# A change to a kernel

A Trainium2 kernel in Tile for eight cores. Each change is traced through the code before it is run; then its result is given, and at the end why.

## The inputs

From the reference program:

~~~python
kernel_name = 'mk_seq_preln_d1_jaxref_r4_c3c013'
~~~

The reference program's inputs, by name, type and shape, before any split over the cores:

~~~text
L0_attn_x: bfloat16 [4, 2048, 512]
L0_attn_time_maa_k: bfloat16 [1, 1, 512]
L0_attn_time_maa_v: bfloat16 [1, 1, 512]
L0_attn_time_maa_r: bfloat16 [1, 1, 512]
L0_attn_time_maa_g: bfloat16 [1, 1, 512]
L0_attn_time_decay: bfloat16 [32, 1]
L0_attn_time_faaaa: bfloat16 [32, 1]
L0_attn_Wr: bfloat16 [512, 512]
L0_attn_Wk: bfloat16 [512, 512]
L0_attn_Wv: bfloat16 [512, 512]
L0_attn_Wg: bfloat16 [512, 512]
L0_attn_Wo: bfloat16 [512, 512]
L0_attn_gamma: bfloat16 [512]
L0_attn_beta: bfloat16 [512]
L0_ffn_W0: bfloat16 [2048, 512]
L0_ffn_bias0: bfloat16 [2048]
L0_ffn_W1: bfloat16 [512, 2048]
L0_ffn_bias1: bfloat16 [512]
~~~

## The kernel

This version passes the check below.

~~~python
from concourse import mybir, bass
BF = mybir.dt.bfloat16
F32 = mybir.dt.float32
I32 = mybir.dt.int32
ALU = mybir.AluOpType
ACT = mybir.ActivationFunctionType
AX = mybir.AxisListType
P = 128
C = 512
NB = 4
NT = 8
H = 32
NF = 16
EPS_LN = 1e-5
EPS_GN = 1e-5 * 144
def input_shard_spec():
    return {}
def kernel(tc, ins, outs):
    nc = tc.nc
    ins = {k: v[tuple(slice(None) for _ in v.shape)] for k, v in ins.items()}
    outs = [o[tuple(slice(None) for _ in o.shape)] for o in outs]
    out = outs[0]
    V, S, G, PE = nc.vector, nc.scalar, nc.gpsimd, nc.tensor
    from contextlib import ExitStack
    with ExitStack() as es:
        sb = es.enter_context(tc.sbuf_pool(name="sb", bufs=1))
        wk = es.enter_context(tc.sbuf_pool(name="wk", bufs=2))
        ps = es.enter_context(tc.psum_pool(name="ps", bufs=1))
        dr = es.enter_context(tc.tile_pool(name="dr", bufs=1, space=bass.MemoryType.DRAM))
        es.enter_context(tc.manual_schedule(engines={mybir.EngineType.Pool}))
        es_early = ExitStack()
        ea = es_early.enter_context(tc.sbuf_pool(name="ea", bufs=1))
        tpb = ps.tile([P, 512], F32, name="tpb")
        half = [0]
        def pmm(name, tag="mm", dt=F32):
            if tag == "tp":
                half[0] ^= 1
                t = tpb[:, 256 * half[0]:256 * half[0] + 256]
                return t if dt == F32 else t.bitcast(dt)
            n = 512 * (1 if dt == F32 else 2)
            return ps.tile([P, n], dt, name=name, tag=tag, bufs={"mm": 3, "sc": 2, "y": 2}[tag])
        def x4(name):
            return ea.tile([P, NB, 512], BF, name=name, tag="x4", bufs=4)
        pid_s = nc.sync.partition_id()
        xf = ins["L0_attn_x"].flatten_outer_dims()
        x = sb.tile([P, NT, C], BF, name="x")
        xh = ea.tile([1, C], BF, name="xh")
        for q in range(4):
            src = xf[bass.ds(pid_s * 1024 + q * 256, 256), :].rearrange("(t p) c -> p t c", p=P)
            nc.sync.dma_start(x[:, 2 * q:2 * q + 2, :], src)
            if q == 0:
                nc.sync.dma_start(xh[:], xf[bass.ds((pid_s * 1024 + 8191) % 8192, 1), :])
        def wT_load(pool, name, nb_out, nb_in):
            t = pool.tile([P, nb_in, nb_out * P], BF, name="wT_" + name)
            nc.sync.dma_start_transpose(t[:], ins[name])
            return t
        td = ins["L0_attn_time_decay"].flatten()
        tdm = ea.tile([8, NB], BF, name="tdm")
        nc.gpsimd.dma_start(tdm[:], td.rearrange("(b h) -> h b", h=8))
        tdu = ea.tile([P, 2, H], BF, name="tdu")
        nc.gpsimd.dma_start(tdu[:, 0, :], td.partition_broadcast(P))
        nc.gpsimd.dma_start(tdu[:, 1, :], ins["L0_attn_time_faaaa"].flatten().partition_broadcast(P))
        vr = ea.tile([16, P], BF, name="vr")
        vr2 = ea.tile([24, P], BF, name="vr2")
        for i, n in enumerate(["time_maa_k", "time_maa_v", "time_maa_r", "time_maa_g"]):
            nc.scalar.dma_start(vr[4 * i:4 * i + 4, :], ins["L0_attn_" + n].flatten().rearrange("(b p) -> b p", p=P))
        wv_nat = x4("wv_nat")
        nc.scalar.dma_start(wv_nat[:], ins["L0_attn_Wv"].rearrange("(o p) c -> p o c", p=P))
        wkT = wT_load(ea, "L0_attn_Wk", 4, 4)
        wrT = wT_load(ea, "L0_attn_Wr", 4, 4)
        wgT = wT_load(ea, "L0_attn_Wg", 4, 4)
        woT = wT_load(sb, "L0_attn_Wo", 4, 4)
        w0T = wT_load(sb, "L0_ffn_W0", NF, 4)
        w1T = wT_load(sb, "L0_ffn_W1", 4, NF)
        first = ExitStack()
        first.enter_context(tc.manual_schedule(engines={mybir.EngineType.PE, mybir.EngineType.Activation, mybir.EngineType.DVE}))
        warm = sb.tile([P, 256], BF, name="warm")
        V.memset(warm[:], 0.5)
        ident = sb.tile([P, P], BF, name="ident")
        V.memset(ident[:], 1.0)
        blk = sb.tile([P, 8, 16], BF, name="blk")
        V.memset(blk[:], 1.0)
        sel = ea.tile([8, P], BF, name="sel")
        V.memset(sel[:], 1.0)
        It = ea.tile([P, 64], BF, name="It")
        V.memset(It[:], 1.0)
        alt = ea.tile([P, 4, 2], F32, name="alt")
        V.memset(alt[:, :, 0:1], 0.0)
        V.memset(alt[:, :, 1:2], 1.0)
        G.affine_select(out=ident[:], in_=ident[:], pattern=[[1, P]], compare_op=ALU.is_equal, fill=0.0, base=0, channel_multiplier=-1)
        G.affine_select(out=blk[:], in_=blk[:], pattern=[[-16, 8], [0, 16]], compare_op=ALU.is_ge, fill=0.0, base=0, channel_multiplier=1)
        G.affine_select(out=blk[:], in_=blk[:], pattern=[[16, 8], [0, 16]], compare_op=ALU.is_ge, fill=0.0, base=15, channel_multiplier=-1)
        G.affine_select(out=sel[:], in_=sel[:], pattern=[[1, P]], compare_op=ALU.is_ge, fill=0.0, base=0, channel_multiplier=-16)
        G.affine_select(out=sel[:], in_=sel[:], pattern=[[-1, P]], compare_op=ALU.is_ge, fill=0.0, base=15, channel_multiplier=16)
        pid_v = nc.vector.partition_id()
        hm = sb.tile([P, 1], F32, name="hm")
        V.tensor_copy(hm[:], alt[:].rearrange("p a b -> p (a b)")[:, bass.ds(pid_v, 1)])
        hmb = ea.tile([1, 1], BF, name="hmb")
        V.tensor_copy(hmb[:], hm[0:1, :])
        cen = ea.tile([P, P], BF, name="cen")
        V.scalar_tensor_tensor(cen[:], blk[:].rearrange("p a b -> p (a b)"), -1.0 / 16, ident[:], ALU.mult, ALU.add)
        par = sb.tile([P, 2], F32, name="par")
        V.tensor_reduce(par[:], blk[:, :, 0:1].rearrange("p (g two) o -> p two (g o)", two=2), AX.X, ALU.add)
        e63 = ea.tile([P, 1], F32, name="e63")
        c64 = ea.tile([P, 17], F32, name="c64")
        ci = ea.tile([P, 64], F32, name="ci")
        Et = ea.tile([P, 64], F32, name="Et")
        for q in range(2):
            r = slice(64 * q, 64 * q + 64)
            G.iota(e63[r, :], [[0, 1]], base=63, channel_multiplier=-1, allow_small_or_imprecise_dtypes=True)
            G.iota(Et[r, :], [[1, 64]], base=-1, channel_multiplier=-1, allow_small_or_imprecise_dtypes=True)
            G.affine_select(out=It[r, :], in_=It[r, :], pattern=[[1, 64]], compare_op=ALU.is_equal, fill=0.0, base=0, channel_multiplier=-1)
        for q in range(2):
            r = slice(64 * q, 64 * q + 64)
            G.affine_select(out=Et[r, :], in_=Et[r, :], pattern=[[1, 64]], compare_op=ALU.is_gt, fill=1e34, base=0, channel_multiplier=-1)
        G.iota(c64[:], [[64, 17]], base=0, channel_multiplier=0, allow_small_or_imprecise_dtypes=True)
        G.iota(ci[:], [[1, 64]], base=0, channel_multiplier=0, allow_small_or_imprecise_dtypes=True)
        v = sb.tile([P, NT, C], BF, name="v")
        nc.gpsimd.dma_start(vr2[0:4, :], ins["L0_attn_gamma"].rearrange("(b p) -> b p", p=P))
        nc.gpsimd.dma_start(vr2[4:8, :], ins["L0_attn_beta"].rearrange("(b p) -> b p", p=P))
        nc.gpsimd.dma_start(vr2[8:24, :], ins["L0_ffn_bias0"].rearrange("(b p) -> b p", p=P))
        b1bc = sb.tile([P, C], BF, name="b1bc")
        nc.gpsimd.dma_start(b1bc[:], ins["L0_ffn_bias1"].partition_broadcast(P))
        def rsqrt_steps(o, var, n, scale, eps, tag):
            v = wk.tile([P, n], F32, name="rs_v" + tag, bufs=2)
            b = wk.tile([P, n], F32, name="rs_b" + tag, bufs=2)
            y = wk.tile([P, n], F32, name="rs_y" + tag, bufs=2)
            y2 = wk.tile([P, n], F32, name="rs_z" + tag, bufs=2)
            yield V.tensor_scalar(v[:], var, 0.5 * scale, 0.5 * eps, ALU.mult, ALU.add)
            yield V.tensor_scalar(y[:].bitcast(I32), v[:].bitcast(I32), -0.5, 1597463007.0 - 4194304.0, ALU.mult, ALU.add)
            for src, dst in ((y[:], y2[:]), (y2[:], o)):
                if n == 1:
                    yield V.tensor_scalar(b[:], src, src, v[:], ALU.mult, ALU.mult)
                    yield V.tensor_scalar(dst, b[:], 1.5, src, ALU.subtract, ALU.mult)
                else:
                    yield V.tensor_tensor(b[:], src, src, ALU.mult)
                    yield V.tensor_tensor(b[:], b[:], v[:], ALU.mult)
                    yield V.scalar_tensor_tensor(dst, b[:], 1.5, src, ALU.subtract, ALU.mult)
        def weave(steps, work):
            work = list(work)
            for _ in steps:
                if work:
                    work.pop(0)()
            for fn in work:
                fn()
        lwrow = ea.tile([P, H], F32, name="lwrow")
        lwP = ea.tile([P, NB], F32, name="lwP")
        kwt = ea.tile([P, H, 16], BF, name="kwt")
        w64 = sb.tile([P, 17, NB], F32, name="w64")
        rwt = sb.tile([P, NB, 64], BF, name="rwt")
        vec = sb.tile([P, 40], F32, name="vec")
        def w64_table():
            for b in range(NB):
                S.activation(w64[:, :, b], c64[:], ACT.Exp, scale=lwP[:, b:b + 1])
        def rw_table():
            for b in range(NB):
                S.activation(rwt[:, b, :], ci[:], ACT.Exp, scale=lwP[:, b:b + 1])
        def late_vectors():
            vt2 = pmm("vt2", "tp", BF)
            PE.transpose(vt2[:, 0:24], vr2[:], ident[0:24, 0:24])
            V.tensor_copy(vec[:, 16:40], vt2[:, 0:24])
        def maa(i, b):
            return vec[:, 4 * i + b:4 * i + b + 1]
        wvT = ea.tile([P, NB, C], BF, name="wvT")
        def wv_centre(b):
            t = pmm("wvp")
            for o in range(4):
                PE.matmul(t[:, o * P:(o + 1) * P], wv_nat[:, o, b * P:(b + 1) * P], cen[:], start=True, stop=True)
            S.copy(wvT[:, b, :], t[:])
        O = 8
        xT = ea.tile([P, NB, 1024 + O], BF, name="xT")
        dT = ea.tile([P, NB, 1024], BF, name="dT")
        mv = ea.tile([P, NT + 1, 2], F32, name="mv")
        rst = ea.tile([P, NT + 1], F32, name="rst")
        V.memset(mv[:, 0, :], 1.0)
        xnh = ea.tile([1, C], BF, name="xnh")
        kT = sb.tile([P, NB, 1024], BF, name="kT")
        Sall = ea.tile([P, 17, NB, 32], F32, name="Sall")
        V.memset(Sall[:, 0], 0.0)
        D = sb.tile([P, 4, 8, 64], BF, name="D")
        xkvs, kvs = {}, {}
        dparts = {}
        def decay_a(g):
            lwg = lwrow[:].rearrange("p (b g q) -> p g b q", b=4, g=4, q=2)[:, g]
            da = wk.tile([P, 4, 2, 64], F32, name="da", tag="f2k", bufs=2)
            Eb = Et[:].unsqueeze(1).unsqueeze(1).to_broadcast([P, 4, 2, 64])
            G.tensor_tensor(da[:], lwg.unsqueeze(3).to_broadcast([P, 4, 2, 64]), Eb, ALU.mult)
            dparts["a", g] = da
        def decay_b(g):
            S.activation(D[:, g], dparts["a", g][:].rearrange("p b q i -> p (b q) i"), ACT.Exp)
        def decay_u(g):
            ug = tdu[:, 1, :].rearrange("p (b g q) -> p g b q", b=4, g=4, q=2)[:, g]
            Ib = It[:].unsqueeze(1).unsqueeze(1).to_broadcast([P, 4, 2, 64])
            ud = ea.tile([P, 4, 2, 64], BF, name="ud", bufs=3)
            G.tensor_tensor(ud[:], ug.unsqueeze(3).to_broadcast([P, 4, 2, 64]), Ib, ALU.mult)
            dparts[g] = ud
        def decay_table(g):
            V.tensor_tensor(D[:, g], D[:, g], dparts[g][:].rearrange("p b q i -> p (b q) i"), ALU.add)
        def stats(i):
            st = wk.tile([P, 6], F32, name="st", bufs=4)
            V.bn_stats(st[:], x[:, i, :])
            V.bn_aggr(mv[:, 1 + i, :], st[:])
        def halo_stats():
            sth = ea.tile([1, 6], F32, name="sth")
            V.bn_stats(sth[:], xh[:])
            V.bn_aggr(mv[0:1, 0, :], sth[:])
        def inv_std(q0, q1):
            c0 = 2 * q0 + (1 if q0 else 0)
            c1 = 2 * q1 + 3
            return rsqrt_steps(rst[:, c0:c1], mv[:, c0:c1, 1], c1 - c0, 1.0, EPS_LN, "lhmn"[q0])
        tps = {}
        def ln_apply(i):
            xi = ea.tile([P, C], BF, name="xn", bufs=3)
            V.tensor_scalar(xi[:], x[:, i, :], mv[:, 1 + i, 0:1], rst[:, 1 + i:2 + i], ALU.subtract, ALU.mult)
            tps[i] = xi
        def ln_transpose(q):
            tps["t", q] = tp = pmm("xtp", "mm", BF)
            for j, i in enumerate((2 * q, 2 * q + 1)):
                for b in range(NB):
                    PE.transpose(tp[:, b * 256 + j * P:b * 256 + (j + 1) * P], tps[i][:, b * P:(b + 1) * P], ident[:])
        def ln_copy(q):
            S.copy(xT[:, :, O + q * 256:O + (q + 1) * 256], tps["t", q][:].rearrange("p (b t) -> p b t", b=NB))
        def shift_diff(q, E):
            lo, hi = q * 256, (q + 1) * 256
            E.tensor_tensor(dT[:, :, lo:hi], xT[:, :, O + lo - 1:O + hi - 1], xT[:, :, O + lo:O + hi], ALU.subtract)
        def mix_alloc(q):
            xkv = x4("xkv")
            xkvs[q] = xkv[:, :, 0:256], xkv[:, :, 256:512]
        def k_mix(q):
            lo, hi = q * 256, (q + 1) * 256
            xk = xkvs[q][0]
            return ([lambda b=b: V.tensor_scalar(xk[:, b, :], dT[:, b, lo:hi], maa(0, b), None, ALU.mult) for b in range(NB)]
                    + [lambda: V.tensor_tensor(xk, xk, xT[:, :, O + lo:O + hi], ALU.add)])
        def v_mix(q):
            lo, hi = q * 256, (q + 1) * 256
            for b in range(NB):
                S.activation(xkvs[q][1][:, b, :], dT[:, b, lo:hi], ACT.Copy, scale=maa(1, b))
        def v_add(q):
            lo, hi = q * 256, (q + 1) * 256
            xv = xkvs[q][1]
            G.tensor_tensor(xv, xv, xT[:, :, O + lo:O + hi], ALU.add)
        def k_proj(q, m):
            lo, hi = q * 256, (q + 1) * 256
            t = pmm("kp")
            for mm in range(2):
                for b in range(NB):
                    PE.matmul(t[:, mm * 256:mm * 256 + 256], wkT[:, b, (m + mm) * P:(m + mm + 1) * P], xkvs[q][0][:, b, :], start=(b == 0), stop=(b == NB - 1))
            S.copy(kT[:, m:m + 2, lo:hi], t[:].rearrange("p (m t) -> p m t", m=2))
        def v_proj(q, j):
            i = 2 * q + j
            t = pmm("vp", "sc")
            for b in range(NB):
                PE.matmul(t[:], xkvs[q][1][:, b, j * P:(j + 1) * P], wvT[:, b, :], start=(b == 0), stop=(b == NB - 1))
            S.copy(v[:, i, :], t[:])
        def kw_transpose(i):
            kvs["t", i] = tk = pmm("tk", "tp", BF)
            for b in range(NB):
                PE.transpose(tk[:, b * P:(b + 1) * P], kT[:, b, i * P:(i + 1) * P], ident[:])
        def kw_scale(i):
            kw = wk.tile([P, C], BF, name="kw", bufs=3)
            V.tensor_tensor(kw[:], kvs["t", i][:, 0:C], kwt[:].rearrange("p h n -> p (h n)"), ALU.mult)
            kvs[i] = kw
        def kv_outer(q):
            kvs["kv", q] = kv = [pmm("kv", "y") for _ in range(2)]
            for j in range(2):
                i = 2 * q + j
                for p in range(16):
                    b, g = p // 4, p % 4
                    for h in range(2):
                        r = slice(64 * h, 64 * h + 64)
                        PE.matmul(kv[h][32 * g:32 * g + 32, j * 128 + b * 32:j * 128 + b * 32 + 32], kvs[i][r, 32 * p:32 * p + 32],
                                  v[r, i, 32 * p:32 * p + 32], start=True, stop=True, tile_position=(64 * h, 32 * g))
        def state_steps(q):
            for j in range(2):
                for h in range(2):
                    c = 4 * q + 2 * j + h
                    yield V.tensor_tensor(Sall[:, c + 1], Sall[:, c], w64[:, 1, :].unsqueeze(2).to_broadcast([P, NB, 32]), ALU.mult)
                    yield V.tensor_tensor(Sall[:, c + 1], Sall[:, c + 1], kvs["kv", q][h][:, j * 128:(j + 1) * 128].rearrange("p (b c) -> p b c", b=4), ALU.add)
        rT = sb.tile([P, NB, 1024], BF, name="rT")
        gT = sb.tile([P, NB, 1024], BF, name="gT")
        rg = {}
        def r_mix(hf):
            lo, hi = hf * 512, (hf + 1) * 512
            rg[0, hf] = xr = x4("xr")
            add = G.tensor_tensor
            if hf == 0:
                mul = [lambda b=b: V.tensor_scalar(xr[:, b, :], dT[:, b, lo:hi], maa(2, b), None, ALU.mult) for b in range(NB)]
            else:
                mul = [lambda b=b: S.activation(xr[:, b, :], dT[:, b, lo:hi], ACT.Copy, scale=maa(2, b)) for b in range(NB)]
            return (mul
                    + [lambda: add(xr[:], xr[:], xT[:, :, O + lo:O + hi], ALU.add)])
        def g_mix(hf):
            lo, hi = hf * 512, (hf + 1) * 512
            rg[1, hf] = xg = x4("xg")
            if hf == 0:
                mul = [lambda b=b: V.tensor_scalar(xg[:, b, :], dT[:, b, lo:hi], maa(3, b), None, ALU.mult) for b in range(NB)]
            else:
                mul = [lambda b=b: S.activation(xg[:, b, :], dT[:, b, lo:hi], ACT.Copy, scale=maa(3, b)) for b in range(NB)]
            return (mul + [lambda: (G if hf else V).tensor_tensor(xg[:], xg[:], xT[:, :, O + lo:O + hi], ALU.add)])
        def run(fns):
            for fn in fns:
                fn()
        def rg_proj(k, hf, m):
            w = wgT if k else wrT
            rg["t", k, hf, m] = t = pmm("rgp")
            for b in range(NB):
                PE.matmul(t[:], w[:, b, m * P:(m + 1) * P], rg[k, hf][:, b, :], start=(b == 0), stop=(b == NB - 1))
        def rg_copy(k, hf, m):
            lo, hi = hf * 512, (hf + 1) * 512
            if k:
                S.activation(gT[:, m, lo:hi], rg["t", k, hf, m][:], ACT.Silu)
            else:
                S.copy(rT[:, m, lo:hi], rg["t", k, hf, m][:])
        wps = pmm("wps", "y")
        def warm_up(n):
            for _ in range(n):
                PE.matmul(wps[:, 0:256], warm[:, 0:P], warm[:], start=True, stop=True)
        warm_up(26)
        S.activation(lwrow[:], tdu[:, 0, :], ACT.Exp)
        lp = pmm("lp", "tp")
        PE.matmul(lp[:, 0:NB], sel[:], tdm[:], start=True, stop=True)
        S.activation(lwP[:], lp[:, 0:NB], ACT.Exp)
        stats(0)
        stats(1)
        halo_stats()
        weave(inv_std(0, 0), [lambda: V.tensor_scalar(lwrow[:], lwrow[:], 1e4, 1e-30, ALU.min, ALU.max),
                              lambda: V.tensor_scalar(lwrow[:], lwrow[:], -1.0, None, ALU.mult),
                              lambda: V.tensor_scalar(lwP[:], lwP[:], 1e4, -1.0, ALU.min, ALU.mult)])
        decay_a(0)
        decay_a(1)
        for b in range(3):
            wv_centre(b)
        S.activation(kwt[:], lwrow[:].unsqueeze(2).to_broadcast([P, H, 16]), ACT.Exp, scale=e63[:])
        ln_apply(0)
        ln_apply(1)
        V.tensor_scalar(xnh[:], xh[:], mv[0:1, 0, 0:1], rst[0:1, 0:1], ALU.subtract, ALU.mult)
        ln_transpose(0)
        hp = pmm("hp", "tp")
        for b in range(NB):
            PE.matmul(hp[:, b:b + 1], xnh[0:1, b * P:(b + 1) * P], hmb[0:1, 0:1], start=True, stop=True)
        ln_copy(0)
        wv_centre(3)
        vt = pmm("vt", "tp", BF)
        PE.transpose(vt[:, 0:16], vr[:], ident[0:16, 0:16])
        warm_up(28)
        decay_b(0)
        decay_b(1)
        decay_u(0)
        decay_u(1)
        decay_a(2)
        decay_a(3)
        stats(2)
        stats(3)
        V.tensor_copy(xT[:, :, O - 1:O], hp[:, 0:NB].unsqueeze(2))
        V.tensor_copy(vec[:, 0:16], vt[:, 0:16])
        mix_alloc(0)
        weave(inv_std(1, 1), [lambda: shift_diff(0, V)] + k_mix(0))
        v_mix(0)
        v_add(0)
        decay_u(2)
        ln_apply(2)
        ln_apply(3)
        k_proj(0, 0)
        ln_transpose(1)
        ln_copy(1)
        k_proj(0, 2)
        stats(4)
        stats(5)
        mix_alloc(1)
        weave(inv_std(2, 2), [lambda: shift_diff(1, V)] + k_mix(1))
        v_mix(1)
        v_add(1)
        v_proj(0, 0)
        v_proj(0, 1)
        ln_apply(4)
        ln_apply(5)
        stats(6)
        stats(7)
        kw_transpose(0)
        kw_transpose(1)
        kw_scale(0)
        kw_scale(1)
        w64_table()
        k_proj(1, 0)
        ln_transpose(2)
        ln_copy(2)
        k_proj(1, 2)
        mix_alloc(2)
        weave(inv_std(3, 3), [lambda: shift_diff(2, V)] + k_mix(2))
        v_mix(2)
        v_add(2)
        v_proj(1, 0)
        v_proj(1, 1)
        kw_transpose(2)
        kw_transpose(3)
        kv_outer(0)
        weave(state_steps(0), [lambda: ln_apply(6), lambda: ln_apply(7), lambda: kw_scale(2), lambda: kw_scale(3), lambda: decay_table(0)])
        decay_u(3)
        k_proj(2, 0)
        ln_transpose(3)
        ln_copy(3)
        k_proj(2, 2)
        mix_alloc(3)
        run([lambda: shift_diff(3, V)] + k_mix(3))
        v_mix(3)
        v_add(3)
        kv_outer(1)
        v_proj(2, 0)
        v_proj(2, 1)
        decay_b(2)
        decay_b(3)
        kw_transpose(4)
        kw_transpose(5)
        xr0 = r_mix(0)
        weave(state_steps(1), xr0[:2] + [lambda: kw_scale(4), lambda: kw_scale(5)] + xr0[2:])
        k_proj(3, 0)
        k_proj(3, 2)
        kv_outer(2)
        rw_table()
        weave(state_steps(2), [lambda g=g: decay_table(g) for g in (1, 2, 3)])
        v_proj(3, 0)
        v_proj(3, 1)
        kw_transpose(6)
        kw_transpose(7)
        kw_scale(6)
        kw_scale(7)
        rg_proj(0, 0, 0)
        rg_copy(0, 0, 0)
        kv_outer(3)
        xg0 = g_mix(0)
        xg1 = g_mix(1)
        weave(state_steps(3), xg0)
        xg1[0]()
        for m in (1, 2, 3):
            rg_proj(0, 0, m)
            rg_copy(0, 0, m)
            xg1[m]()
        Sx = ea.tile([P, 9, NB * 32], BF, name="Sx")
        Sme = ea.tile([P, NB * 32], BF, name="Sme")
        V.tensor_copy(Sme[:], Sall[:, 16].rearrange("p b c -> p (b c)"))
        V.memset(Sx[:, 0], 0.0)
        late_vectors()
        with tc.collective(replica_groups=[list(range(8))], shared_outs=[Sx[:]], sems=1) as cc:
            n = cc.remote_dma_broadcast_einops(Sx[:, 1:9, :], Sme[:], remote_sem=cc.sems[0], repeat="R p f -> S p R f")
            cc.wait_inc(cc.sems[0], n, acquire=[Sx[:]])
        Sin = ea.tile([P, NB, 32], F32, name="Sin")
        sc3 = sb.tile([P, 16, NB, 32], BF, name="sc3")
        sc2s = {}
        def take_state():
            marks["Sin"] = name_of(V.tensor_scalar(Sin[:].rearrange("p b c -> p (b c)"), Sx[:].rearrange("p r f -> p (r f)")[:, bass.ds(pid_v * 128, 128)], hm[:], None, ALU.mult))
        def states_a(c, E):
            sc2s[c] = sc2 = wk.tile([P, 4, NB, 32], F32, name="sc2", tag="f2k", bufs=2)
            E.tensor_tensor(sc2[:], w64[:, c:c + 4, :].unsqueeze(3).to_broadcast([P, 4, NB, 32]),
                            Sin[:].unsqueeze(1).to_broadcast([P, 4, NB, 32]), ALU.mult)
        def states_b(c, E):
            E.tensor_tensor(sc3[:, c:c + 4], sc2s[c][:], Sall[:, c:c + 4], ALU.add)
        smask = blk[:].rearrange("p a b -> p (a b)").rearrange("p (g c) -> p g c", g=4)
        x1s, zTs = {}, {}
        marks = {}
        NOSYNC = mybir.DependencyInfo(mybir.DependencyClass.NoSync, mybir.DependencyReason.DATA)
        def name_of(inst):
            return (inst.ins if hasattr(inst, "ins") else inst).name
        def hold(inst, mark):
            if mark in marks:
                tc.add_manual_dep(inst.ins if hasattr(inst, "ins") else inst, marks[mark], NOSYNC, reason="earlier tiles first")
        def attn(i, t0, when=None):
            ts = slice(i * P, (i + 1) * P)
            L = {}
            rTi = rT[:, :, ts].rearrange("p b (q i) -> p b q i", q=2)
            out = []
            def at(key, t):
                def put(fn):
                    out.append((when[key] if when and key in when else t0 + t, fn))
                    return fn
                return put
            for s in range(2):
                @at(f"rAB{s}", -2.4 + 0.6 * s)
                def _(s=s):
                    if s == 0:
                        L["rAB"] = wk.tile([P, NB, 2, 2, 64], BF, name="rAB", bufs=2)
                    if i == 0 or i >= 3:
                        m = V.tensor_scalar(L["rAB"][:, :, :, s, :], rTi, par[:, s:s + 1], None, ALU.mult)
                    else:
                        m = S.activation(L["rAB"][:, :, :, s, :], rTi, ACT.Copy, scale=par[:, s:s + 1])
                    if i >= 4:
                        hold(m, "x2_2")
            @at("rw", -6.0)
            def _():
                L["rw"] = wk.tile([P, NB, 2, 64], BF, name="rw", bufs=2)
                m = (G if i >= 2 else V).tensor_tensor(L["rw"][:], rTi, rwt[:].unsqueeze(2).to_broadcast([P, NB, 2, 64]), ALU.mult)
            for g in range(4):
                @at(f"sc{g}", 0.5 * g if g < 2 else 0.2 + 0.6 * (g - 1))
                def _(g=g):
                    L["t", g] = t = pmm("scp", "sc")
                    for q in range(2):
                        for b in range(NB):
                            c = 2 * i + q
                            PE.matmul(t[64 * q:64 * q + 64, b * 128:(b + 1) * 128], kT[32 * g:32 * g + 32, b, c * 64:c * 64 + 64],
                                      L["rAB"][32 * g:32 * g + 32, b, q].rearrange("p a i -> p (a i)"), start=True, stop=True,
                                      tile_position=(32 * g, 64 * q))
                @at(f"m{g}", 0.6 + 0.6 * g)
                def _(g=g):
                    L[g] = a = wk.tile([P, NB, 2, 64], BF, name="attm", bufs=5)
                    m = V.tensor_tensor(a[:].rearrange("p b q i -> p (b q) i"), L["t", g][:].rearrange("p (h i) -> p h i", i=64), D[:, g], ALU.mult)
                    if i >= 4:
                        hold(m, "x2_2")
            @at("sbd", -5.5)
            def _():
                L["sbd"] = sbd = wk.tile([P, 2, NB, 4, 32], BF, name="sbd", bufs=2)
                (G if i >= 2 else V).tensor_tensor(sbd[:].rearrange("p q b g c -> p (q b) g c"),
                                sc3[:, 2 * i:2 * i + 2].rearrange("p q b c -> p (q b) c").unsqueeze(2).to_broadcast([P, 8, 4, 32]),
                                smask.unsqueeze(1).to_broadcast([P, 8, 4, 32]), ALU.mult)
            for gs, t in (((0, 1), 3.2), ((2, 3), 3.8)):
                @at(f"av{gs[0]}", t)
                def _(gs=gs):
                    if gs[0] == 0:
                        L["yp"] = pmm("yp", "y")
                    for g in gs:
                        for b in range(NB):
                            for s in range(2):
                                h = 8 * b + 2 * g + s
                                for q in range(2):
                                    r = slice(64 * q, 64 * q + 64)
                                    PE.matmul(L["yp"][r, h * 16:h * 16 + 16], L[g][r, b, s, :], v[r, i, h * 16:h * 16 + 16], start=(h == 0), stop=False,
                                              tile_position=(64 * q, 64 * q), skip_group_check=True)
            @at("inter", 4.4)
            def _():
                for b in range(NB):
                    for q in range(2):
                        PE.matmul(L["yp"][64 * q:64 * q + 64, b * P:(b + 1) * P], L["rw"][:, b, q],
                                  L["sbd"][:, q, b].rearrange("p g c -> p (g c)"), start=False, stop=True, tile_position=(0, 64 * q),
                                  skip_group_check=True)
            @at("ysq", 4.9)
            def _():
                L["ysq"] = wk.tile([P, C], F32, name="ysq", tag="f2k", bufs=2)
                S.activation(L["ysq"][:], L["yp"][:], ACT.Square)
            @at("ysb", 5.4)
            def _():
                L["ysb"] = wk.tile([P, C], BF, name="ysb", bufs=2)
                marks[f"ysb{i}"] = name_of(S.copy(L["ysb"][:], L["yp"][:]))
            @at("vs", 5.6)
            def _():
                L["vs"] = wk.tile([P, H], F32, name="vs", bufs=2)
                L["rs"] = wk.tile([P, H], F32, name="rs", bufs=2)
                V.tensor_reduce(L["vs"][:], L["ysq"][:].rearrange("p (h n) -> p h n", n=16), AX.X, ALU.add)
                L["gn"] = rsqrt_steps(L["rs"][:], L["vs"][:], H, 1.0 / 16, EPS_GN, "g")
            for k in range(8):
                at(f"gn{k}", 6.4 + 0.22 * k)(lambda: next(L["gn"]))
            @at("yn", 8.5)
            def _():
                L["yn"] = yn = wk.tile([P, C], BF, name="yn", bufs=2)
                marks[f"yn{i}"] = name_of(V.tensor_tensor(yn[:].rearrange("p (h n) -> p h n", n=16), L["ysb"][:].rearrange("p (h n) -> p h n", n=16),
                                L["rs"][:].unsqueeze(2).to_broadcast([P, H, 16]), ALU.mult))
            @at("gt", 9.2)
            def _():
                L["ty"] = ty = pmm("ty", "tp", BF)
                for b in range(NB):
                    PE.transpose(ty[:, b * P:(b + 1) * P], L["yn"][:, b * P:(b + 1) * P], ident[:])
            for b in range(NB):
                @at(f"zn{b}", 9.7 + 0.35 * b)
                def _(b=b):
                    if b == 0:
                        L["zn"] = wk.tile([P, NB, P], BF, name="zn", bufs=2)
                    S.activation(L["zn"][:, b, :], L["ty"][:, b * P:(b + 1) * P], ACT.Identity, bias=vec[:, 20 + b:21 + b], scale=vec[:, 16 + b:17 + b])
            @at("z", 11.2)
            def _():
                L["z"] = wk.tile([P, NB, P], BF, name="z", bufs=2)
                V.tensor_tensor(L["z"][:], L["zn"][:], gT[:, :, ts], ALU.mult)
            @at("op", 11.8)
            def _():
                L["o"] = o = pmm("op", "y")
                for b in range(NB):
                    PE.matmul(o[:], L["z"][:, b, :], woT[:, b, :], start=(b == 0), stop=(b == NB - 1))
            @at("x1", 13.0)
            def _():
                L["x1"] = wk.tile([P, C], BF, name="x1", bufs=2)
                V.tensor_tensor(L["x1"][:], L["o"][:], x[:, i, :], ALU.add)
            @at("st", 13.7)
            def _():
                L["st"] = wk.tile([P, 6], F32, name="st2", bufs=2)
                V.bn_stats(L["st"][:], L["x1"][:])
            @at("mv", 14.4)
            def _():
                L["mv"] = wk.tile([P, 2], F32, name="mv2", bufs=2)
                V.bn_aggr(L["mv"][:], L["st"][:])
                L["rs2"] = wk.tile([P, 1], F32, name="rs2", bufs=2)
                L["ln"] = rsqrt_steps(L["rs2"][:], L["mv"][:, 1:2], 1, 1.0, EPS_LN, "2")
            for k in range(6):
                at(f"ln{k}", 14.6 + 0.22 * k)(lambda: next(L["ln"]))
            @at("x1b", 15.5)
            def _():
                x1s[i] = wk.tile([P, C], BF, name="x1b", bufs=5)
                G.tensor_tensor(x1s[i][:], L["x1"][:], b1bc[:], ALU.add)
            @at("x2", 16.7)
            def _():
                L["x2"] = wk.tile([P, C], BF, name="x2", bufs=2)
                marks[f"x2_{i}"] = name_of(V.tensor_scalar(L["x2"][:], L["x1"][:], L["mv"][:, 0:1], L["rs2"][:], ALU.subtract, ALU.mult))
            @at("tz", 17.2)
            def _():
                zTs[i] = wk.tile([P, NB, P], BF, name="zT", bufs=3)
                L["tz"] = tz = pmm("tz", "tp", BF)
                for b in range(NB):
                    PE.transpose(tz[:, b * P:(b + 1) * P], L["x2"][:, b * P:(b + 1) * P], ident[:])
            @at("zt", 17.6)
            def _():
                marks[f"zt{i}"] = name_of(S.copy(zTs[i][:], L["tz"][:, 0:512].rearrange("p (b t) -> p b t", b=NB)))
            return out
        la, pieces, cc = None, None, None
        of = out.flatten_outer_dims().rearrange("(r t p) c -> r t p c", r=8, t=NT)
        NDR = 2
        HALF = (0, 256), (256, 512)
        cuts = {i: HALF if i >= 6 else ((0, C),) for i in range(NT)}
        parts = [(i, c0, c1) for i in range(NT) for c0, c1 in cuts[i]]
        def send(i, ot, c0, c1):
            k = parts.index((i, c0, c1))
            sem = cc.sems[k]
            n = cc.remote_dma_broadcast_einops(pieces[k][:], ot[:, c0:c1], remote_sem=sem, repeat="R p f -> S R p f" if k < NDR else "R p f -> S p R f")
            cc.wait_inc(sem, n, acquire=[pieces[k][:]])
            nc.sync.dma_start(of[:, i] if k < NDR else of[:, i, :, c0:c1].rearrange("r p c -> p r c"), pieces[k][:])
        def ffn(i):
            L = {}
            def up(f):
                if f == 0:
                    L["h"] = la.tile([P, NF, P], BF, name="hT", bufs=3)
                L["t"] = t = pmm("fp")
                for o in range(2):
                    for b in range(NB):
                        PE.matmul(t[:, o * P:(o + 1) * P], w0T[:, b, (f + o) * P:(f + o + 1) * P], zTs[i][:, b, :], start=(b == 0), stop=(b == NB - 1))
                for o in range(2):
                    S.activation(L["h"][:, f + o, :], t[:, o * P:(o + 1) * P], ACT.Gelu, bias=vec[:, 24 + f + o:25 + f + o])
            def down(f, n, c0, c1):
                if f == 0:
                    L["e", c0] = pmm("ep")
                    if c0 == 0:
                        L["ot"] = la.tile([P, C], BF, name="ot", bufs=4)
                for f in range(f, f + n):
                    PE.matmul(L["e", c0][:, c0:c1], L["h"][:, f, :], w1T[:, f, c0:c1], start=(f == 0), stop=(f == NF - 1))
                if f == NF - 1:
                    V.tensor_tensor(L["ot"][:, c0:c1], L["e", c0][:, c0:c1], x1s[i][:, c0:c1], ALU.add)
                    send(i, L["ot"], c0, c1)
            ups = [lambda f=f: up(f) for f in range(0, NF, 2)]
            n = 2 * len(cuts[i])
            return ups, [lambda f=f, c0=c0, c1=c1: down(f, n, c0, c1) for c0, c1 in cuts[i] for f in range(0, NF, n)]
        units = []
        def spread(work, t0, t1):
            for k, fn in enumerate(work):
                units.append((t0 + (t1 - t0) * k / len(work), fn))
        def chain(key, n, t0, dt=0.22):
            return {f"{key}{k}": t0 + dt * k for k in range(n)}
        first_tiles = [
            dict(rAB0=0.0, rAB1=0.3, sc0=0.6, sc1=0.7, m0=1.0, m1=1.6, sc2=2.0, sc3=2.1, m2=2.5, m3=3.1, rw=3.2, av0=4.9, av2=5.0, sbd=5.9, inter=5.95,
                 ysq=7.0, ysb=7.5, vs=7.6, **chain("gn", 8, 8.2, 0.2), yn=10.0, gt=10.9, **chain("zn", 4, 11.2, 0.3), z=12.7, op=13.2, x1=14.3,
                 st=15.0, mv=15.8, **chain("ln", 6, 16.0), x1b=15.3, x2=17.4, tz=17.8, zt=18.05),
            dict(rAB0=0.1, rAB1=0.4, sc0=3.45, sc1=3.5, m0=6.1, m1=6.6, rw=6.9, sc2=7.2, sc3=8.05, m2=10.7, m3=11.3, sbd=11.9, av0=11.95, av2=12.1,
                 inter=13.9, ysq=14.6, ysb=15.0, vs=15.7, **chain("gn", 8, 16.1), yn=17.95, gt=22.1, **chain("zn", 4, 22.6, 0.3), z=24.1, op=24.6,
                 x1=25.6, st=28.3, mv=28.6, **chain("ln", 6, 28.8), x1b=26.5, x2=30.1, tz=30.4, zt=30.6),
            dict(rAB0=8.6, rAB1=9.2, sc0=11.92, sc1=11.93, m0=12.8, m1=13.4, sc2=13.95, sc3=13.96, rw=13.0, sbd=14.0, m2=18.4, m3=19.0, av0=20.4, av2=20.8,
                 inter=22.5, ysq=24.0, ysb=24.4, vs=24.6, **chain("gn", 8, 25.3), yn=27.5, gt=28.3, **chain("zn", 4, 28.7, 0.3), z=30.2, op=30.45,
                 x1=31.7, st=32.4, mv=33.1, **chain("ln", 6, 33.3), x1b=32.0, x2=34.6, tz=35.0, zt=35.2),
            dict(rAB0=27.6, rAB1=27.7, sc0=29.5, sc1=29.55, m0=30.35, m1=30.4, sc2=30.66, sc3=30.67, rw=31.0, sbd=31.5, m2=34.7, m3=34.8, av0=35.4, av2=35.5,
                 inter=35.6)]
        for i, t0 in enumerate([0.0, 0.0, 15.7, 30.9, 39.0, 50.0, 61.0, 72.0]):
            units += attn(i, t0, first_tiles[i] if i < 4 else None)
        units += [(4.0, take_state), (4.2, lambda: states_a(0, V)), (4.8, lambda: states_b(0, V))]
        for k, t in ((1, 5.9), (2, 14.2), (3, 16.0)):
            units += [(t, lambda k=k: states_a(4 * k, G)), (t + 0.2, lambda k=k: states_b(4 * k, G))]
        units += [(0.2, xg1[4])]
        xr1 = r_mix(1)
        units += list(zip((4.3, 5.0, 5.6, 7.9, 8.3), xr1))
        for k, hf, ts in ((1, 0, (-0.2, 0.8, 2.3, 3.6)), (1, 1, (7.3, 8.1, 9.0, 11.0)), (0, 1, (13.98, 15.0, 16.2, 17.3))):
            for m, t in enumerate(ts):
                units += [(t, lambda k=k, hf=hf, m=m: rg_proj(k, hf, m)), (min(t + (1.15 if t != 11.0 else 1.5), 18.0), lambda k=k, hf=hf, m=m: rg_copy(k, hf, m))]
        gload = ea.tile([P, 1], F32, name="gload")
        units.append((13.0, lambda: S.activation(gload[:], vec[:, 0:1], ACT.Gelu)))
        ups, downs = zip(*[ffn(i) for i in range(NT)])
        spread(ups[0], 22.9, 28.75)
        spread(downs[0], 28.75, 36.5)
        spread(ups[1], 31.0, 38.0)
        for i, t0, t1 in ((2, 38.0, 49.0), (3, 49.0, 60.0), (4, 60.0, 71.0), (5, 71.0, 82.0), (6, 82.0, 93.0)):
            spread(ups[i], t0, t1)
            spread(downs[i - 1], t0 + 0.3, t1 + 0.3)
        spread(downs[6], 94.0, 98.0)
        spread(ups[7], 98.0, 102.0)
        spread(downs[7], 102.0, 106.0)
        units.sort(key=lambda u: u[0])
        cces = ExitStack()
        for t, fn in units:
            if t >= 35.3:
                first.close()
            if la is None and t >= 18.15:
                es_early.close()
                la = es.enter_context(tc.sbuf_pool(name="la", bufs=1))
                pieces = [dr.tile([8, P, C], BF, name=f"piece{i}") if i < NDR else la.tile([P, 8, c1 - c0], BF, name=f"piece{i}")
                          for i, (_, c0, c1) in enumerate(parts)]
                cc = cces.enter_context(tc.collective(replica_groups=[list(range(8))], shared_outs=[p[:] for p in pieces], sems=len(parts)))
            fn()
        cces.close()
~~~

## The check

Each version is built for the chip and then run in the instruction-level simulator with its race detector on. The run must end, and the outputs must be finite and agree with the reference within bounds. A version can fail by a data race, a semaphore race, a deadlock, NaN or inf, wrong values, a read of memory that it has not written, or a refusal by the build. The simulator fills memory that was never written with NaN and refuses most reads of bytes that still belong to an earlier tile. Tile gives a tile its slot at its first write; tiles of one tag take their slots in the order in which the code first writes them, while other ready work may be reordered; a deadlock over slots is found when the kernel is built.

## Change 1, to the kernel above

~~~diff
--- before.py
+++ after.py
@@ -292,11 +292,9 @@
         def g_mix(hf):
             lo, hi = hf * 512, (hf + 1) * 512
             rg[1, hf] = xg = x4("xg")
-            if hf == 0:
-                mul = [lambda b=b: V.tensor_scalar(xg[:, b, :], dT[:, b, lo:hi], maa(3, b), None, ALU.mult) for b in range(NB)]
-            else:
-                mul = [lambda b=b: S.activation(xg[:, b, :], dT[:, b, lo:hi], ACT.Copy, scale=maa(3, b)) for b in range(NB)]
-            return (mul + [lambda: (G if hf else V).tensor_tensor(xg[:], xg[:], xT[:, :, O + lo:O + hi], ALU.add)])
+            mul = [lambda b=b: S.activation(xg[:, b, :], dT[:, b, lo:hi], ACT.Copy, scale=maa(3, b)) for b in range(NB)]
+            cut = ((G, 0, 4),) if hf else ((G, 0, 2), (V, 2, 4))
+            return mul + [lambda E=E, a=a, z=z: E.tensor_tensor(xg[:, a:z, :], xg[:, a:z, :], xT[:, a:z, O + lo:O + hi], ALU.add) for E, a, z in cut]
         def run(fns):
             for fn in fns:
                 fn()
@@ -418,8 +416,14 @@
         kv_outer(2)
         rw_table()
         weave(state_steps(2), [lambda g=g: decay_table(g) for g in (1, 2, 3)])
+        xg0 = g_mix(0)
+        xg0[0]()
         v_proj(3, 0)
+        xg0[1]()
         v_proj(3, 1)
+        xg0[4]()
+        xg0[2]()
+        xg0[3]()
         kw_transpose(6)
         kw_transpose(7)
         kw_scale(6)
@@ -427,18 +431,18 @@
         rg_proj(0, 0, 0)
         rg_copy(0, 0, 0)
         kv_outer(3)
-        xg0 = g_mix(0)
+        xg0[5]()
+        Sx = ea.tile([P, 9, NB * 32], BF, name="Sx")
+        Sme = ea.tile([P, NB * 32], BF, name="Sme")
+        V.memset(Sx[:, 0], 0.0)
+        weave(state_steps(3), [])
         xg1 = g_mix(1)
-        weave(state_steps(3), xg0)
         xg1[0]()
         for m in (1, 2, 3):
             rg_proj(0, 0, m)
             rg_copy(0, 0, m)
             xg1[m]()
-        Sx = ea.tile([P, 9, NB * 32], BF, name="Sx")
-        Sme = ea.tile([P, NB * 32], BF, name="Sme")
         V.tensor_copy(Sme[:], Sall[:, 16].rearrange("p b c -> p (b c)"))
-        V.memset(Sx[:, 0], 0.0)
         late_vectors()
         with tc.collective(replica_groups=[list(range(8))], shared_outs=[Sx[:]], sems=1) as cc:
             n = cc.remote_dma_broadcast_einops(Sx[:, 1:9, :], Sme[:], remote_sem=cc.sems[0], repeat="R p f -> S p R f")
@@ -653,9 +657,9 @@
                  st=15.0, mv=15.8, **chain("ln", 6, 16.0), x1b=15.3, x2=17.4, tz=17.8, zt=18.05),
             dict(rAB0=0.1, rAB1=0.4, sc0=3.45, sc1=3.5, m0=6.1, m1=6.6, rw=6.9, sc2=7.2, sc3=8.05, m2=10.7, m3=11.3, sbd=11.9, av0=11.95, av2=12.1,
                  inter=13.9, ysq=14.6, ysb=15.0, vs=15.7, **chain("gn", 8, 16.1), yn=17.95, gt=22.1, **chain("zn", 4, 22.6, 0.3), z=24.1, op=24.6,
-                 x1=25.6, st=28.3, mv=28.6, **chain("ln", 6, 28.8), x1b=26.5, x2=30.1, tz=30.4, zt=30.6),
+                 x1=25.6, st=28.3, mv=28.6, **chain("ln", 6, 28.8), x1b=26.5, x2=30.1, tz=30.45, zt=30.6),
             dict(rAB0=8.6, rAB1=9.2, sc0=11.92, sc1=11.93, m0=12.8, m1=13.4, sc2=13.95, sc3=13.96, rw=13.0, sbd=14.0, m2=18.4, m3=19.0, av0=20.4, av2=20.8,
-                 inter=22.5, ysq=24.0, ysb=24.4, vs=24.6, **chain("gn", 8, 25.3), yn=27.5, gt=28.3, **chain("zn", 4, 28.7, 0.3), z=30.2, op=30.45,
+                 inter=22.5, ysq=24.0, ysb=24.4, vs=24.6, **chain("gn", 8, 25.3), yn=27.5, gt=28.3, **chain("zn", 4, 28.7, 0.3), z=29.5, op=30.0,
                  x1=31.7, st=32.4, mv=33.1, **chain("ln", 6, 33.3), x1b=32.0, x2=34.6, tz=35.0, zt=35.2),
             dict(rAB0=27.6, rAB1=27.7, sc0=29.5, sc1=29.55, m0=30.35, m1=30.4, sc2=30.66, sc3=30.67, rw=31.0, sbd=31.5, m2=34.7, m3=34.8, av0=35.4, av2=35.5,
                  inter=35.6)]
@@ -673,8 +677,8 @@
         gload = ea.tile([P, 1], F32, name="gload")
         units.append((13.0, lambda: S.activation(gload[:], vec[:, 0:1], ACT.Gelu)))
         ups, downs = zip(*[ffn(i) for i in range(NT)])
-        spread(ups[0], 22.9, 28.75)
-        spread(downs[0], 28.75, 36.5)
+        spread(ups[0], 23.6, 28.75)
+        spread(downs[0], 28.75, 33.15)
         spread(ups[1], 31.0, 38.0)
         for i, t0, t1 in ((2, 38.0, 49.0), (3, 49.0, 60.0), (4, 60.0, 71.0), (5, 71.0, 82.0), (6, 82.0, 93.0)):
             spread(ups[i], t0, t1)
~~~

### Trace

1. The diff in order.
- `g_mix`: the multiply for `hf=0` moves to ACT. For `hf=0` the add is cut into `(G, 0, 2)` and `(V, 2, 4)`. Buffers: `xg` (tag `x4`, 4 slots), `dT`, `xT`, `vec`.
- `xg0 = g_mix(0)` is called before `v_proj(3, 0)`, and its pieces are spread by index.
- `Sx`, `Sme` and the `Sx[:, 0]` memset move before `weave(state_steps(3), [])`. `xg1 = g_mix(1)` follows that weave.
- Tile 1: `tz` goes from 30.4 to 30.45 (PSUM `tpb` halves).
- Tile 2: `z` goes from 30.2 to 29.5 and `op` from 30.45 to 30.0 (tags `zn`, `z`, PSUM tag `y`).
- `spread(ups[0], 23.6, 28.75)` and `spread(downs[0], 28.75, 33.15)` (PSUM tag `mm`, `hT`, `ot`, the first `send`).

2. Indices of `g_mix`. For `hf=0` the list has 4 multiplies plus 2 adds, so indices 0 to 5. The calls are 0, 1, 4, 2, 3, 5: all six, once each. Index 4 adds blocks 0 and 1 after multiplies 0 and 1; index 5 adds blocks 2 and 3 after multiplies 2 and 3. For `hf=1` there are 4 plus 1: `xg1[0]`, `xg1[m]` for m = 1, 2, 3, and `(0.2, xg1[4])`. The lambdas bind `E`, `a`, `z`, `b` as defaults, and `xg` is local to each call. Nothing is skipped.

3. Are the inputs of the earlier `xg0` ready? It reads `dT` and `xT` columns 0 to 511, written by `shift_diff(0, V)`, `shift_diff(1, V)`, `ln_copy(0)`, `ln_copy(1)`, and `maa(3, b)` = `vec[:, 12+b]`, written by `V.tensor_copy(vec[:, 0:16], vt[:, 0:16])`. All stand earlier. The Pool add has only SBUF operands, so the bar on PSUM for that engine, stated in the Trainium skill's PSUM page, is not touched. This closes.

4. Slots of `x4` in first-write order: `wv_nat`, `xkv0`, `xkv1`, `xkv2`, `xkv3`, `xr0`, `xg0`, `xg1`, `xr1`. `xg0` is the seventh and takes what `xkv1` held; that tile's last reader is `v_proj(1, 1)`, well before. `xg1` needs `xkv2`, last read in `v_proj(2, 1)`, also before. `xr1` needs `xkv3`, last read in `v_proj(3, 1)`. Does the earlier `xg0` wait on anything coded after it? It does not.

5. `Sx` and `Sme`. Both are single tiles of `ea` with `bufs=1`, so the same bytes are taken, only earlier. `V.memset(Sx[:, 0], 0.0)` still precedes the collective, and `V.tensor_copy(Sme[:], Sall[:, 16]...)` still follows `weave(state_steps(3), [])`. With an empty work list `weave` exhausts the generator, so `Sall[:, 16]` is complete. Closed.

6. `tpb` halves near the moved `tz`. A tp half is taken again two tp calls later, so each reader must be coded before that. The calls run: `gt` of tile 1 at 22.1 (`zn` to 23.5), `gt` of tile 2 at 28.3 (`zn` at 28.7 to 29.6), `tz` of tile 1 at 30.45 (`zt` at 30.6), `tz` of tile 2 at 35.0 (`zt` at 35.2). No half is rewritten before its readers are coded.

7. Tile 2's `z`. `chain("zn", 4, 28.7, 0.3)` gives zn0 = 28.7, zn1 = 29.0, zn2 = 29.3, zn3 = 29.6. The new `z` is 29.5. `units.sort(key=lambda u: u[0])` puts `z` between zn2 and zn3. Does `z` need all four blocks? Its line is `V.tensor_tensor(L["z"][:], L["zn"][:], gT[:, :, ts], ALU.mult)`: the whole `[P, NB, P]` tile, block 3 included. Block 3 is written only by `S.activation(L["zn"][:, b, :], ...)` with b = 3, which is coded afterwards.

8. Can dependency tracking put it right? The tracked edges follow the order in which the code issues accesses. When `z` is traced, block 3 of this `zn` has no writer, so no read-after-write edge exists. The later activation gets a write-after-read edge on `z` instead. So `z` runs first whatever the timing.

9. What lies in those bytes? `zn` has `bufs=2`: tile 0 takes one slot, tile 1 the second, and tile 2 takes tile 0's slot at its first write, zn0 at 28.7. Columns 384 to 511 of that slot hold tile 0's block 3, written at 12.1 and not rewritten since for this tile. The read therefore touches bytes that still belong to an earlier tile, which the check refuses. Were the read allowed, the stale block would enter `op` at 30.0 and make tile 2 wrong, but the refusal comes first.

10. Tile 2's `op` at 30.0 is after `z` at 29.5. On tag `y`, tile 2's `yp` is last read at 24.4 (`ysb`), `op` of tile 1 is read at 25.6, `op` of tile 2 at 31.7, and `yp` of tile 3 comes at 35.4. Two slots are enough.

11. The FFN spreads. `ups[0]` from 23.6 reads `zTs[0]`, written at 18.05. Its last unit is before 28.75, where `down(0, ...)` starts reading `h`. `downs[0]` has 8 units spaced 0.55, the last at 32.6. Its `ep` lives from 28.75 to 32.6 beside `fp` tiles of `ups[1]` at 31.0 and 31.875; the one at 32.75 comes after the `ep` is read. Three `mm` slots hold these. `x1s[0]` is from 15.3. Closed.

12. The first `send` moves from about 35.5 to 32.6, after `cc` is entered at 18.15. Its semaphore index is still `parts.index((0, 0, 512))` = 0, and it stays the first send, so counts and pairing do not change. The Pool work for tile 4 (`rw` at 33.0, `sbd` at 33.5) now follows it in order; the builder's code for the collective is not printed, and nothing visible makes a cycle.

13. Weighing: the one fault is tile 2's `z` at 29.5, coded before `zn3` at 29.6. It is certain on every schedule, because the read gets no edge on the later write, and the write-after-read edge makes that write wait for the read. The forecast is a refused read of another tile's leftover bytes in `zn`, block 3, met when tile 2 is gated.

Verdict before the run: it reads memory that it has not written, or goes out of bounds (chance of passing: 3 in 100).

### Result

The version read memory that it had not written, or went out of bounds.

~~~text
concourse.bass_interp.WorkerFailure: Worker process crashed during simulation: 1 (exit code 1), 2 (exit code 1), 3 (exit code 1), 4 (exit code 1), 5 (exit code 1), 6 (exit code 1), 7 (exit code 1), 8 (exit code 1)
Worker 1 raised RuntimeError: Attempt to read data for sbuf tensor zn_1759 (id: 196) accessed memory that's potentially conflicting with
- zn_1311 (line 567, id: 138)
(The other workers' errors are in this exception's `raised`, and on stderr.)
~~~

## Trying a fix

Steps 7 to 9 found this. The message's `zn_1759` is likely tile 2's `zn`, and `zn_1311` (line 567, id 138) likely tile 0's. The repair must place `z` after `zn3` and before `op` at 30.0; 29.65 does so. No other printed `z` precedes its `zn3`.

~~~diff
--- before.py
+++ after.py
@@ -660,5 +660,5 @@
                  x1=25.6, st=28.3, mv=28.6, **chain("ln", 6, 28.8), x1b=26.5, x2=30.1, tz=30.45, zt=30.6),
             dict(rAB0=8.6, rAB1=9.2, sc0=11.92, sc1=11.93, m0=12.8, m1=13.4, sc2=13.95, sc3=13.96, rw=13.0, sbd=14.0, m2=18.4, m3=19.0, av0=20.4, av2=20.8,
-                 inter=22.5, ysq=24.0, ysb=24.4, vs=24.6, **chain("gn", 8, 25.3), yn=27.5, gt=28.3, **chain("zn", 4, 28.7, 0.3), z=29.5, op=30.0,
+                 inter=22.5, ysq=24.0, ysb=24.4, vs=24.6, **chain("gn", 8, 25.3), yn=27.5, gt=28.3, **chain("zn", 4, 28.7, 0.3), z=29.65, op=30.0,
                  x1=31.7, st=32.4, mv=33.1, **chain("ln", 6, 33.3), x1b=32.0, x2=34.6, tz=35.0, zt=35.2),
             dict(rAB0=27.6, rAB1=27.7, sc0=29.5, sc1=29.55, m0=30.35, m1=30.4, sc2=30.66, sc3=30.67, rw=31.0, sbd=31.5, m2=34.7, m3=34.8, av0=35.4, av2=35.5,
~~~

With `z=29.65` the fourth activation, at 29.6, is traced first, so the whole-tile read gets its read-after-write edge and `op` at 30.0 still follows `z`. No tile, slot or semaphore count changes. What remains is a second fault hidden by the refusal: the first `send` now falls at 32.6, before `first.close()`, and the `mm` slots are shared there. Three slots suffice by the printed times, so passing is likely. Chance of passing: 92 in 100.

The patched version passed the check.

The run confirms that `z=29.65` cures the fault: block 3 is written before the multiply reads it, without extra order. It gives up 0.15 of the move of `z` from 30.2; `op=30.0` stays. A chain step of 0.25, with `zn3` at 29.45, would keep `z=29.5`, but was not run. The pass covers the earlier first `send` and the `mm` slots only together with the other edits, and the patched version was not run on a chip.

## Why change 1 failed

The deciding rule comes from how Tile records accesses: dependencies follow the order in which the code issues them, so a read coded before its write gets no edge from it. The sorted times set that order here. Before the change `z=30.2` stood after the fourth `zn` at 29.6.

A chip would be harmed too, by this reading (not run): DVE would multiply tile 0's old block 3 into tile 2 without any error.

The trace in hindsight. The forecast was right, and by the true cause. Steps 7 to 9 decided it and hold. Step 5 is loose on one point that decides nothing: it has `Sx` and `Sme` both take their bytes earlier, but a tile gets its slot at its first write, and `V.tensor_copy(Sme[:], ...)` did not move, so of the two only `Sx` takes its bytes earlier.

Step 12 leaned on collective code that is not printed. The patched version keeps every other edit of change 1 and passes, which settles in the simulator the doubts about the `x4` order, the `tpb` halves, the `mm` slots and the earlier first `send`. The trace named no second fault, and the run showed none.

To carry over. When a hand-set time in a sorted unit list is moved, compare it with the time of every unit that writes its operands, here the fourth `zn` at 29.6, because a read coded ahead of its write gets no dependency on it.
